# Four alternating grouped-query and multi-head cross-attention layers over four interleaved streams

A Trainium2 kernel in raw Bass, and a series of changes to it. Each change is traced through the code, then its result is given.

Each of `NIT` rounds runs 16 slots, one (stream, layer) item per slot; even slots hold grouped-query items, odd slots multi-head items, and the last layer of stream 3 falls into slot 1 of the next round. Within a slot each engine works on several items at once: the scores and softmax of item `j`, the values of `p = j - 1`, the output projections of `o = j - 2` or `u = j - 3`, and context products for item `j` and later items. PE multiplies high and low half-precision parts into the PSUM buffers `so`, `ring_c`, `ring_t` and `misc`; ScalarE makes most high parts and the exponentials, VectorE most low parts, softmax shift, normalisation and residuals, and GpSimd the rest. SP moves inputs, outputs and the transposes of the probabilities. Engines are ordered only by counting semaphores: `PER_ITEM` gives the increments per item and `at` turns them into the count that a wait must see.

## The inputs

The reference program's inputs, by name, type and shape:

~~~text
x: float32 [64, 128, 128]
ctx_2048: float32 [64, 77, 256]
mask_S_fk1: float32 [128]
mask_S_fk0: float32 [128]
L0_xattn_wq: float32 [128, 128]
L0_xattn_wk: float32 [256, 32]
L0_xattn_wv: float32 [256, 32]
L0_xattn_wo: float32 [128, 128]
L0_xattn_norm_w: float32 [128]
L1_xattn_Wq: float32 [128, 1024]
L1_xattn_Wk: float32 [256, 1024]
L1_xattn_Wv: float32 [256, 1024]
L1_xattn_Wo: float32 [1024, 128]
L1_xattn_bo: float32 [128]
L1_xattn_token_indices_A: int32 [2]
L1_xattn_token_indices_B: int32 [2]
L2_xattn_wq: float32 [128, 128]
L2_xattn_wk: float32 [256, 32]
L2_xattn_wv: float32 [256, 32]
L2_xattn_wo: float32 [128, 128]
L2_xattn_norm_w: float32 [128]
L3_xattn_Wq: float32 [128, 1024]
L3_xattn_Wk: float32 [256, 1024]
L3_xattn_Wv: float32 [256, 1024]
L3_xattn_Wo: float32 [1024, 128]
L3_xattn_bo: float32 [128]
L3_xattn_token_indices_A: int32 [2]
L3_xattn_token_indices_B: int32 [2]
~~~

## The kernel

This version passes the check below. Parts that the changes do not touch are left out, as marked.

~~~python
from contextlib import ExitStack
import numpy as np
import concourse.bass as bass
from concourse import mybir
ALU = mybir.AluOpType
ACT = mybir.ActivationFunctionType
AX_X = mybir.AxisListType.X
F32 = mybir.dt.float32
F16 = mybir.dt.float16
BF16 = mybir.dt.bfloat16
I32 = mybir.dt.int32
P = 128
H = 16
EPS = 1e-5
SUPPRESS = 20.0
STREAMS = 4
LAYERS = 4
SLOTS = STREAMS * LAYERS
PLACES = [0, 3, 8, 11]
ITEMS = [next((st, la, int(2 * st + PLACES[la] >= SLOTS)) for st in range(STREAMS) for la in range(LAYERS)
              if (2 * st + PLACES[la]) % SLOTS == j) for j in range(SLOTS)]
HI, LO = 0, 1
def build(nc, x_d, ctx_d, mask_a_d, mask_b_d, gqa_w, mha_w, out_d):
    B, T, D = x_d.shape
    S, C = ctx_d.shape[1:]
    KC = C // P
    GD = D // H
    KVG = gqa_w[0]["wk"].shape[1] // GD
    R = H // KVG
    INNER = mha_w[0]["Wq"].shape[1]
    MD = INNER // H
    NOC = INNER // P
    HPC = P // MD
    HS = H * S
    BANK = 512
    NIT = B // STREAMS
    TAIL = max(j for j in range(SLOTS) if ITEMS[j][2]) + 4
    assert T == P and D == P and GD * R * 4 == P and HS <= 3 * BANK
    W_GQA = 16.0
    W_M = 16.0
    W_V = 64.0
    W_P = 4096.0
    MHA_SCALE = float(MD) ** -0.5 / W_M
    Y_SCALE = 1.0 / (W_V * W_V)
    SS_MUL = GD * W_GQA ** 4 / D
    SS_ADD = GD * W_GQA ** 4 * EPS
    def stream(j):
        return ITEMS[j % SLOTS][0]
    def layer(j):
        return ITEMS[j % SLOTS][1]
    def is_gqa(j):
        return layer(j) % 2 == 0
    def following(j):
        return j + (3 if is_gqa(j) else 5)
    def m_place(h):
        return h % HPC * NOC + h // HPC
    def round_of(it, j):
        return it + j // SLOTS - ITEMS[j % SLOTS][2]
    def exists(it, j):
        return not isinstance(it, int) or 0 <= round_of(it, j) < NIT
    HEADS_G = BANK // S
    G_CHUNKS = [(h, min(H, h + HEADS_G)) for h in range(0, H, HEADS_G)]
    V_CHUNKS = [(n, n + BANK) for n in range(0, INNER, BANK)]
    HEADS_O = 6
    HALF = H // 2
    gqa_only, mha_only = (1, 0, 1, 0), (0, 1, 0, 1)
    dma = (16,) * 4
    first_only, last_only, each, two = (1, 0, 0, 0), (0, 0, 0, 1), (1, 1, 1, 1), (2, 2, 2, 2)
    NG = len(G_CHUNKS)
    n_ctx = (1, NG) * 2
    n_cv = (0, len(V_CHUNKS)) * 2
    n_o = (1, 2, 1, 2)
    mha_dma = (0, 16, 0, 16)
    PER_ITEM = {
        "q_raw": gqa_only, "q_hi": gqa_only, "q_lo": gqa_only, "kb": gqa_only,
        "ms": gqa_only, "rstd": gqa_only, "sq": gqa_only, "xb": mha_only,
        "s_raw": two, "s_max": two, "s_sub": two, "p_exp": two, "p_hi": two, "p_lo": two,
        "ctx_raw": n_ctx, "ctx_hi": n_ctx, "ctx_lo": n_ctx,
        "cv_raw": n_cv, "cv_hi": n_cv, "cv_lo": n_cv,
        "turned_hi0": dma, "turned_hi1": dma, "turned_lo0": dma, "turned_lo1": dma,
        "ot_raw": gqa_only, "ot_hi": gqa_only, "ot_lo": gqa_only,
        "o_hi": mha_only, "o_lo": mha_only, "turned_o_hi": mha_dma, "turned_o_lo": mha_dma,
        "o_raw": n_o, "o_rcp": two, "o_norm": n_o,
        "yg_raw": gqa_only, "ym_raw": mha_only, "xg_f32": gqa_only, "xg_hi": gqa_only, "xg_lo": gqa_only,
        "xm_f32": mha_only, "xm_hi": mha_only, "xm_lo": mha_only,
        "x_in": first_only, "ct_raw": first_only, "ct_hi": first_only, "ct_lo": first_only,
        "xr_raw": last_only, "xr": last_only, "out": last_only,
    }
    def at(name, it, j, k):
        per = [PER_ITEM[name][ITEMS[n][1]] for n in range(SLOTS)]
        late = [PER_ITEM[name][ITEMS[n][1]] * ITEMS[n][2] for n in range(SLOTS)]
        it, j = it + j // SLOTS, j % SLOTS
        if isinstance(it, int) and it <= 0:
            return sum(per[:j]) - sum(late[:j]) + k if it == 0 else 0
        if isinstance(it, int) and it == NIT:
            return it * sum(per) - sum(late) + sum(late[:j]) + k
        return it * sum(per) - sum(late) + sum(per[:j]) + k
    def chunks(j):
        if is_gqa(j):
            return [(j + 1, "ctx", k) for k in range(NG)]
        return [(j + 1, "ctx", 0)] + [(j, "cv", k) for k in range(len(V_CHUNKS))]
    assert NG == 3 and len(V_CHUNKS) == 2
    def bank_of(j, fam, k):
        return k % 2 if fam == "cv" or not is_gqa(j) else 1
    def bank_before(it, j, fam, k):
# ... lines 106 to 108 left out
        while place >= 0:
            item = order[place][0]
            if exists(it, item) and not (isinstance(it, int) and it * SLOTS + item < 0):
                return order[place]
            place -= 2
        return None
    def x_sem(j, part):
        return ("xg_" if is_gqa(j) else "xm_") + part
    with ExitStack() as ctx:
        def sb(name, shape, dt):
            return ctx.enter_context(nc.sbuf_tensor(name, shape, dt))
        def ps(name, shape):
            return ctx.enter_context(nc.psum_tensor(name, shape, F32))
        def sem(name):
            return ctx.enter_context(nc.semaphore(name))
# ... lines 124 to 134 left out
        def in_arena(width, dt):
            words = width if dt == F32 else (width + 1) // 2
            view = arena[:, taken[0]:taken[0] + words]
            taken[0] += words
            assert taken[0] <= ARENA
            return view if dt == F32 else view.bitcast(dt)[:, 0:width]
# ... lines 141 to 206 left out
        V_COL = KVG * S
        X_IN, Y_GQA = slice(0, T), slice(P, 2 * P)
        X_RES = slice(2 * P, 2 * P + D)
        SS_COL = HS + 64
# ... lines 211 to 229 left out
        NB = len(prep_banks)
        NTQ = NOC // 4
        NTK = NOC * KC // 4
        NMM = H * KC // 4
        PREP = NTQ + NTK + NMM
        block = ctx.enter_context(nc.Block())
        @block.sync
        def _(sp):
# ... lines 238 to 270 left out
            def turn(it, j, part, half):
                x = (HI, LO)[part == "lo"]
                name = f"turned_{part}{half}"
                sp.wait_ge(sems["p_" + part], at("p_" + part, it, j, half + 1))
                sp.nop(nofuse=True)
                if part == "hi" and half == 0 and exists(it, j - 2):
                    sp.wait_ge(sems["o_raw"], at("o_raw", it, j - 2, n_o[layer(j - 2)]))
                    sp.nop(nofuse=True)
                if exists(it, j - 1):
                    sp.wait_ge(sems[name], at(name, it, j - 1, 16))
                    sp.nop(nofuse=True)
                hs = slice(half * HALF, (half + 1) * HALF)
                sp.dma_start(p_t[j % 2][:, x, hs, :], p_s[j % 2][:, x, hs, :].rearrange("p h s -> p (h s)"), transpose=True).then_inc(sems[name], 16)
            def turn_out(it, j):
                for x, part in ((HI, "hi"), (LO, "lo")):
                    sp.wait_ge(sems["o_" + part], at("o_" + part, it, j, 1))
                    sp.nop(nofuse=True)
                    if exists(it, j - 2):
                        sp.wait_ge(sems["ym_raw"], at("ym_raw", it, j - 2, 1))
                        sp.nop(nofuse=True)
                        sp.wait_ge(sems["turned_o_" + part], at("turned_o_" + part, it, j - 2, 16))
                        sp.nop(nofuse=True)
                    sp.dma_start(o_t[:, x, :, :], o_s[:, x, :], transpose=True).then_inc(sems["turned_o_" + part], 16)
            def slot(it, j):
                e, o, u = j + 2, j - 2, j - 3
                more = layer(e) == 0 and exists(it, e) and exists(it + 1, e)
                st, n = stream(e), round_of(it, e) + 1
                if not is_gqa(j) and exists(it, o):
                    turn_out(it, o)
                if more:
                    sp.wait_ge(sems["x_in"], at("x_in", it, e, 1))
                    sp.dma_start(x_nat[st][:, :], x_d[n * STREAMS + st, :, :]).then_inc(load_x[st], 16)
                    sp.wait_ge(sems["ct_raw"], at("ct_raw", it, e, 1))
                    sp.dma_start(ctx_nat[st][:, :], ctx_d[n * STREAMS + st, :, :]).then_inc(load_c[st], 16)
                if exists(it, j):
                    for part in ("hi", "lo"):
                        for half in range(2):
                            turn(it, j, part, half)
                if layer(u) == LAYERS - 1 and exists(it, u):
                    sp.wait_ge(sems["out"], at("out", it, u, 1))
                    sp.dma_start(out_d[round_of(it, u) * STREAMS + stream(u), :, :], y_out[stream(u)][:, :]).then_inc(stored[stream(u)], 16)
            for j in range(-2, SLOTS):
                slot(0, j)
            with sp.Fori(1, NIT - 2) as it:
                for j in range(SLOTS):
                    slot(it, j)
            for j in range(2 * SLOTS):
                slot(NIT - 2 + j // SLOTS, j % SLOTS)
            for j in range(TAIL):
                slot(NIT, j)
            for st in range(STREAMS):
                sp.wait_ge(stored[st], 16 * (NIT + 1))
        @block.gpsimd
        def _(pool):
            pool.memset(ident[:, :], 0.0).then_inc(pool_step, 1)
            pool.wait_ge(pool_step, 1)
# ... lines 327 to 337 left out
            for n in range(2):
                pool.memset(v_gqa[n][:, :, :, :], 0.0).then_inc(pool_step, 1)
                pool.memset(v_mha[n][:, :, :, :], 0.0).then_inc(pool_step, 1)
            for n in range(STREAMS):
                pool.memset(y_out[n][:, :], 0.0).then_inc(stored[n], 16)
            pool.wait_ge(pool_step, 5)
            for n in range(2):
# ... lines 345 to 360 left out
            def slot(it, j):
                par, p, o, e, u = j % 2, j - 1, j - 2, j + 2, j - 3
                if is_gqa(j) and exists(it, j):
                    r = j // 2 % 2
                    pool.wait_ge(sems["ms"], at("ms", it, j, 1))
                    pool.tensor_tensor(rstd[:, r:r + 1], ms[:, r:r + 1], minus_half[:, :], ALU.pow).then_inc(sems["rstd"], 1)
                if is_gqa(o) and exists(it, o):
                    x_parts(it, following(o))
                if exists(it, j):
                    for k in range(2):
                        hs = slice(k * HALF, (k + 1) * HALF)
                        pool.wait_ge(sems["p_hi"], at("p_hi", it, j, k + 1))
                        pool.tensor_tensor(p_s[par][:, LO, hs, 0:S], probs[:, hs, :], p_s[par][:, HI, hs, 0:S], ALU.subtract).then_inc(sems["p_lo"], 1)
                if is_gqa(j):
                    if exists(it, e) and (layer(e) == 0 or exists(it, u)):
                        x_parts(it, e)
                    if exists(it, p):
                        pool.wait_ge(sems["o_hi"], at("o_hi", it, p, 1))
                        pool.tensor_tensor(o_s[:, LO, :], o_n, o_s[:, HI, :], ALU.subtract).then_inc(sems["o_lo"], 1)
# ... lines 380 to 389 left out
        def _(act):
            def high(out, in_, scale):
                return act.activation(out, in_, ACT.Copy, scale=scale)
            def split_out(n):
                act.wait_ge(load_vo, 32 * (n + 1))
                high(wv_m[n][:, HI], st_wv, W_V).then_inc(split_vo, 1)
                high(wo_m[n][:, HI], st_wo, W_V).then_inc(split_vo, 1)
            def fold_high(n):
                for c in range(NMM):
                    k = n * PREP + NTQ + NTK + c
                    act.wait_ge(prep_raw, k + 1)
                    high(m_w[n][:, HI].rearrange("p h k c -> p (h k c)")[:, c * BANK:(c + 1) * BANK], prep_banks[k % NB], W_M).then_inc(prep_hi, 1)
            split_out(0)
            fold_high(0)
            act.wait_ge(load_small, 16 * SMALL_LOADS)
            act.wait_ge(dve_ready, 1)
            for n in range(2):
                high(wq_r[n][:, HI], st_gq[:, n, :].rearrange("p (g a e) -> p g a e", g=KVG, a=1).to_broadcast([P, KVG, 4, R * GD]), W_GQA).then_inc(split_gqa, 1)
                for kc in range(KC):
                    high(wk_r[n][:, HI, kc], st_gk[:, n, kc, :].rearrange("p (g a e) -> p g a e", g=KVG, a=1).to_broadcast([P, KVG, 4 * R, GD]), W_GQA).then_inc(split_gqa, 1)
                high(wv_g[n][:, HI], st_gv[:, n, :, :], W_V).then_inc(split_gqa, 1)
                high(wo_g[n][:, HI], st_go[:, n, :], W_V).then_inc(split_gqa, 1)
            split_out(1)
            fold_high(1)
            def turn_context(it, j):
                act.wait_ge(sems["ct_raw"], at("ct_raw", it, j, 1))
                high(ctx_t[stream(j)][:, HI], ring_t[:, 1, 0:KC * S].rearrange("p (k s) -> p k s", s=S), 1.0).then_inc(sems["ct_hi"], 1)
            def context_chunk(it, j, fam, k):
                b = bank_of(j, fam, k)
                act.wait_ge(sems[fam + "_raw"], at(fam + "_raw", it, j, k + 1))
                if is_gqa(j):
                    if not (isinstance(it, int) and at("kb", it, j, 0) == 0):
                        act.wait_ge(sems["kb"], at("kb", it, j, 0))
                    high(k_rep[:, :, :], ring_c[:, b, 0:KVG * S].rearrange("p (g s) -> p g s", s=S), 1.0)
                    ins = high(v_gqa[j // 2 % 2][0:S, :, HI, 0:GD], ring_c[0:S, b, V_COL:V_COL + KVG * GD].rearrange("p (g d) -> p g d", d=GD), 1.0)
                elif fam == "ctx":
                    h0, h1 = G_CHUNKS[k]
                    ins = high(g_s[:, HI, h0 * S:h1 * S], ring_c[:, b, 0:(h1 - h0) * S], 1.0)
                else:
                    n0, n1 = V_CHUNKS[k]
                    ins = high(v_mha[j // 2 % 2][0:S, HI, n0 // MD:n1 // MD, 0:MD], ring_c[0:S, b, :].rearrange("p (h d) -> p h d", d=MD), 1.0)
                ins.then_inc(sems[fam + "_hi"], 1)
            def exponentials(it, j):
                r = j // 2 % 2
                if is_gqa(j):
                    act.wait_ge(sems["rstd"], at("rstd", it, j, 1))
                if not (isinstance(it, int) and at("p_lo", it, j, 0) == 0):
                    act.wait_ge(sems["p_lo"], at("p_lo", it, j, 0))
                for k in range(2):
                    hs = slice(k * HALF, (k + 1) * HALF)
                    act.wait_ge(sems["s_sub"], at("s_sub", it, j, k + 1))
                    act.activation(probs[:, hs, :], shifted[:, hs, :], ACT.Exp, bias=log_w[:, :],
                                   scale=rstd[:, r:r + 1] if is_gqa(j) else MHA_SCALE).then_inc(sems["p_exp"], 1)
                    act.wait_ge(sems["p_exp"], at("p_exp", it, j, k + 1))
                    if k == 0 and exists(it, j - 2):
                        for name in ("hi0", "hi1", "lo0", "lo1"):
                            act.wait_ge(sems["turned_" + name], at("turned_" + name, it, j - 2, 16))
                    high(p_s[j % 2][:, HI, hs, 0:S], probs[:, hs, :], 1.0).then_inc(sems["p_hi"], 1)
            def slot(it, j):
                c, p, e, u = j + 1, j - 1, j + 2, j - 3
                mine = [a for a in chunks(j) if exists(it, a[0])]
                if is_gqa(j):
                    if exists(it, u) and layer(u) == LAYERS - 1:
                        act.wait_ge(sems["xr_raw"], at("xr_raw", it, u, 1))
                        if exists(it, u - 2) and layer(u - 2) == LAYERS - 1:
                            act.wait_ge(sems["out"], at("out", it, u - 2, 1))
                        if layer(e) == 0 and exists(it, e):
                            act.wait_ge(sems["ct_raw"], at("ct_raw", it, e, 1))
                        high(x_res[:, :], ring_t[:, 1, X_RES], 1.0).then_inc(sems["xr"], 1)
                    if layer(e) == 0 and exists(it, e):
                        turn_context(it, e)
                    for a in mine[:2]:
                        context_chunk(it, *a)
                    if exists(it, j):
                        exponentials(it, j)
                    for a in mine[2:]:
                        context_chunk(it, *a)
                    if exists(it, p):
                        act.wait_ge(sems["o_norm"], at("o_norm", it, p, 2))
                        if exists(it, p - 2):
                            for part in ("hi", "lo"):
                                act.wait_ge(sems["turned_o_" + part], at("turned_o_" + part, it, p - 2, 16))
                        high(o_s[:, HI, :], o_n, 1.0).then_inc(sems["o_hi"], 1)
                    return
                if exists(it, c):
                    context_chunk(it, c, "ctx", 0)
                if exists(it, j):
                    exponentials(it, j)
                if exists(it, c):
                    act.wait_ge(sems["q_raw"], at("q_raw", it, c, 1))
                    high(q_rep[:, :, :], ring_t[:, 1, :].rearrange("p (g t) -> p g t", t=T), 1.0).then_inc(sems["q_hi"], 1)
                if exists(it, j):
                    context_chunk(it, j, "cv", 0)
                if exists(it, p):
                    act.wait_ge(sems["ot_raw"], at("ot_raw", it, p, 1))
                    high(o_tg[:, HI, :], ring_t[:, 0, 0:T], 1.0).then_inc(sems["ot_hi"], 1)
                if exists(it, j):
                    context_chunk(it, j, "cv", 1)
            for j in range(-2, SLOTS):
                slot(0, j)
            with act.Fori(1, NIT - 1) as it:
                for j in range(SLOTS):
                    slot(it, j)
# ... lines 493 to 497 left out
        def _(dve):
            def low(out, in_, scale, hi):
                return dve.scalar_tensor_tensor(out=out, in0=in_, scalar=scale, in1=hi, op0=ALU.mult, op1=ALU.subtract)
            steps = [0]
            def step(ins):
                steps[0] += 1
                ins.then_inc(dve_step, 1)
                dve.wait_ge(dve_step, steps[0])
            def turned_weights(n):
                for c in range(NTQ + NTK):
# ... lines 508 to 510 left out
                    o = (c if c < NTQ else c - NTQ) * BANK
                    dve.tensor_copy(dst[:, o:o + BANK], prep_banks[k % NB]).then_inc(prep_free, 1)
            def fold_low(n):
                for c in range(NMM):
# ... lines 515 to 519 left out
            def split_out(n):
                dve.wait_ge(split_vo, 2 * (n + 1))
                low(wv_m[n][:, LO], st_wv, W_V, wv_m[n][:, HI]).then_inc(vo_free, 1)
                low(wo_m[n][:, LO], st_wo, W_V, wo_m[n][:, HI]).then_inc(vo_free, 1)
# ... lines 524 to 561 left out
            def split_gqa_weights():
                NSPLIT = 3 + KC
# ... lines 564 to 587 left out
            def turn_context(it, j):
                st = stream(j)
                dve.wait_ge(sems["ct_hi"], at("ct_hi", it, j, 1))
                low(ctx_t[st][:, LO], ring_t[:, 1, 0:KC * S].rearrange("p (k s) -> p k s", s=S), 1.0, ctx_t[st][:, HI]).then_inc(sems["ct_lo"], 1)
            def context_chunk(it, j, fam, k):
                b = bank_of(j, fam, k)
                dve.wait_ge(sems[fam + "_hi"], at(fam + "_hi", it, j, k + 1))
                if is_gqa(j):
                    raw = ring_c[:, b, 0:KVG * S].rearrange("p (g s) -> p g s", s=S)
                    v = v_gqa[j // 2 % 2]
                    low(k_rep[32:64], raw[32:64], 1.0, k_rep[32:64])
                    low(k_rep[96:128], raw[96:128], 1.0, k_rep[96:128])
                    ins = low(v[0:S, :, LO, 0:GD], ring_c[0:S, b, V_COL:V_COL + KVG * GD].rearrange("p (g d) -> p g d", d=GD), 1.0, v[0:S, :, HI, 0:GD])
                elif fam == "ctx":
                    h0, h1 = G_CHUNKS[k]
                    ins = low(g_s[:, LO, h0 * S:h1 * S], ring_c[:, b, 0:(h1 - h0) * S], 1.0, g_s[:, HI, h0 * S:h1 * S])
                else:
                    n0, n1 = V_CHUNKS[k]
                    v, hs = v_mha[j // 2 % 2], slice(n0 // MD, n1 // MD)
                    ins = low(v[0:S, LO, hs, 0:MD], ring_c[0:S, b, :].rearrange("p (h d) -> p h d", d=MD), 1.0, v[0:S, HI, hs, 0:MD])
                ins.then_inc(sems[fam + "_lo"], 1)
            def spread_keys(it, j):
                dve.wait_ge(sems["ctx_lo"], at("ctx_lo", it, j, 1))
                for r in range(R):
                    ins = dve.tensor_scalar(k_bd[:, :, r, :], k_rep[:, :, :], head_mask[:, r:r + 1], None, ALU.mult)
                ins.then_inc(sems["kb"], 1)
            def normalise(it, j, k):
                dve.wait_ge(sems["o_raw"], at("o_raw", it, j, k + 1))
                if is_gqa(j):
                    o = so_flat[:, 0:H * 2 * (GD + 1)].rearrange("p (h a d) -> p h a d", a=2, d=GD + 1)
                    r = den_r[:, 0:H].unsqueeze(2)
                    dst, width = o_ng[:, :].rearrange("p (h d) -> p h d", d=GD), [P, H, GD]
                    den = o[:, :, HI, GD:GD + 1]
                    dve.reciprocal(r, den)
                    dve.tensor_copy(dst, o[:, :, LO, 0:GD]).then_inc(sems["o_rcp"], 1)
                    dve.wait_ge(sems["o_rcp"], at("o_rcp", it, j, 1))
                    dve.tensor_tensor(dst, dst, o[:, :, HI, 0:GD], ALU.add).then_inc(sems["o_rcp"], 1)
                    dve.wait_ge(sems["o_rcp"], at("o_rcp", it, j, 2))
                    dve.tensor_tensor(dst, dst, r.to_broadcast(width), ALU.mult).then_inc(sems["o_norm"], 1)
                    return
                else:
                    b0, nb, nh = ((0, 2, HEADS_O), (2, 1, H - 2 * HEADS_O))[k]
                    o = so[:, b0:b0 + nb, 0:nh * (MD + 1)].rearrange("p b (h d) -> p b h d", d=MD + 1)
                    h0 = b0 * HEADS_O
                    r = den_r[:, h0:h0 + nb * nh].rearrange("p (b h a) -> p b h a", h=nh, a=1)
                    dst = o_n[:, h0 * MD:(h0 + nb * nh) * MD].rearrange("p (b h d) -> p b h d", h=nh, d=MD)
                    num, den, width = o[:, :, :, 0:MD], o[:, :, :, MD:MD + 1], [P, nb, nh, MD]
                    if k == 0 and exists(it, j - 2):
                        dve.wait_ge(sems["o_lo"], at("o_lo", it, j - 2, 1))
                dve.reciprocal(r, den).then_inc(sems["o_rcp"], 1)
                dve.wait_ge(sems["o_rcp"], at("o_rcp", it, j, k + 1))
                dve.tensor_tensor(dst, num, r.to_broadcast(width), ALU.mult).then_inc(sems["o_norm"], 1)
            def first_x(it, j):
                dve.wait_ge(sems["x_in"], at("x_in", it, j, 1))
                dve.tensor_copy(x_f[stream(j)][:, :], ring_t[:, 0, X_IN]).then_inc(sems["xg_f32"], 1)
            def finish(it, p):
                st = stream(p)
                if is_gqa(p):
                    dve.wait_ge(sems["yg_raw"], at("yg_raw", it, p, 1))
                else:
                    dve.wait_ge(sems["ym_raw"], at("ym_raw", it, p, 1))
                if layer(p) == LAYERS - 1:
                    dve.wait_ge(sems["xr"], at("xr", it, p, 1))
                    dve.wait_ge(stored[st], 16 * (round_of(it, p) + 1))
                    dve.scalar_tensor_tensor(out=y_out[st][:, :], in0=misc[:, 0:D], scalar=Y_SCALE, in1=x_res[:, :],
                                             op0=ALU.mult, op1=ALU.add).then_inc(sems["out"], 1)
                    return
                y, base = ring_t[:, 0, Y_GQA], x_f[st]
                if not is_gqa(p):
                    dve.wait_ge(sems["xb"], at("xb", it, p, 1))
                    y, base = misc[:, 0:T], x_b[st]
                dve.scalar_tensor_tensor(out=x_f[st][:, :], in0=y, scalar=Y_SCALE, in1=base[:, :],
                                         op0=ALU.mult, op1=ALU.add).then_inc(sems[x_sem(following(p), "f32")], 1)
            def softmax_shift(it, j):
                r = j // 2 % 2
                halves = [slice(k * HALF, (k + 1) * HALF) for k in range(2)]
                for k, hs in enumerate(halves):
                    dve.wait_ge(sems["s_raw"], at("s_raw", it, j, k + 1))
                    if is_gqa(j) and k == 0:
                        dve.tensor_scalar(ms[:, r:r + 1], so_flat[:, SS_COL:SS_COL + 1], SS_MUL, SS_ADD, ALU.mult, ALU.add).then_inc(sems["ms"], 1)
                    dve.tensor_reduce(row_max[:, hs], s_view[:, hs, :], AX_X, ALU.max).then_inc(sems["s_max"], 1)
                for k, hs in enumerate(halves):
                    dve.wait_ge(sems["s_max"], at("s_max", it, j, k + 1))
                    if k == 0 and not (isinstance(it, int) and at("p_exp", it, j, 0) == 0):
                        dve.wait_ge(sems["p_exp"], at("p_exp", it, j, 0))
                    dve.tensor_tensor(shifted[:, hs, :], s_view[:, hs, :], row_max[:, hs].unsqueeze(2).to_broadcast([P, HALF, S]),
                                      ALU.subtract).then_inc(sems["s_sub"], 1)
            def slot(it, j):
                c, p, o, e, u = j + 1, j - 1, j - 2, j + 2, j - 3
                mine = [a for a in chunks(j) if exists(it, a[0])]
                if exists(it, j):
                    softmax_shift(it, j)
                if is_gqa(j):
                    if exists(it, o):
                        finish(it, o)
                    if layer(e) == 0 and exists(it, e):
                        first_x(it, e)
                        turn_context(it, e)
                    for a in mine[:2]:
                        context_chunk(it, *a)
                    if exists(it, p):
                        normalise(it, p, 0)
                        normalise(it, p, 1)
                    for a in mine[2:]:
                        context_chunk(it, *a)
                    if exists(it, u):
                        finish(it, u)
                    return
                if exists(it, c):
                    context_chunk(it, c, "ctx", 0)
                    spread_keys(it, c)
                if exists(it, p):
                    normalise(it, p, 0)
                if exists(it, c):
                    dve.wait_ge(sems["q_hi"], at("q_hi", it, c, 1))
                    low(q_rep[64:128], ring_t[64:128, 1, :].rearrange("p (g t) -> p g t", t=T), 1.0, q_rep[64:128]).then_inc(sems["q_lo"], 1)
                if exists(it, j):
                    context_chunk(it, j, "cv", 0)
                if exists(it, p):
                    dve.wait_ge(sems["ot_hi"], at("ot_hi", it, p, 1))
                    low(o_tg[:, LO, :], ring_t[:, 0, 0:T], 1.0, o_tg[:, HI, :]).then_inc(sems["ot_lo"], 1)
                if exists(it, j):
                    context_chunk(it, j, "cv", 1)
            for j in range(-2, SLOTS):
                slot(0, j)
            with dve.Fori(1, NIT - 1) as it:
                for j in range(SLOTS):
                    slot(it, j)
            for j in range(SLOTS):
                slot(NIT - 1, j)
# ... lines 718 to 720 left out
        def _(pe):
            def split_product(out, terms):
                passes = [(a[x], b[y]) for a, b in terms for x, y in ((HI, HI), (HI, LO), (LO, HI))]
                for n, (a, b) in enumerate(passes):
                    ins = pe.matmul(out, a, b, start=(n == 0), stop=(n == len(passes) - 1))
                return ins
            def hl(f):
                return f(HI), f(LO)
# ... lines 729 to 754 left out
            pe.wait_ge(consts_pool, CONSTS)
            pe.wait_ge(dve_ready, 1 + 2 * (KVG + KC * KVG + 2))
            pe.wait_ge(dve_step, DVE_STEPS)
            def turn_context(it, j):
                st = stream(j)
                pe.wait_ge(load_c[st], 16 * (round_of(it, j) + 1))
                for kc in range(KC):
                    ins = pe.transpose(ring_t[:, 1, kc * S:(kc + 1) * S], ctx_nat[st][:, kc * P:(kc + 1) * P], ident[0:S, 0:S])
                ins.then_inc(sems["ct_raw"], 1)
            def turn_x(it, j):
                st = stream(j)
                pe.wait_ge(load_x[st], 16 * (round_of(it, j) + 1))
                pe.transpose(ring_t[:, 0, X_IN], x_nat[st][:, :], ident[:, :]).then_inc(sems["x_in"], 1)
            def context_chunk(it, j, fam, k):
                st, n = stream(j), layer(j) // 2
                b = bank_of(j, fam, k)
                if layer(j) == 0:
                    pe.wait_ge(sems["ct_lo"], at("ct_lo", it, j, 1))
                if last := bank_before(it, j, fam, k):
                    item, prev, i = last
                    pe.wait_ge(sems[prev + "_lo"], at(prev + "_lo", it, item, i + 1))
                ct = ctx_t[st]
                if is_gqa(j):
                    for g in range(KVG):
                        split_product(ring_c[:, b, g * S:(g + 1) * S],
                                      [(hl(lambda i: wk_r[n][:, i, kc, g].rearrange("p a d -> p (a d)")), hl(lambda i: ct[:, i, kc, :]))
                                       for kc in range(KC)])
                    ins = split_product(ring_c[0:S, b, V_COL:V_COL + KVG * GD],
                                        [(hl(lambda i: ct[:, i, kc, :]), hl(lambda i: wv_g[n][:, i, kc, :])) for kc in range(KC)])
                elif fam == "ctx":
                    h0, h1 = G_CHUNKS[k]
                    for h in range(h0, h1):
                        ins = split_product(ring_c[:, b, (h - h0) * S:(h - h0 + 1) * S],
                                            [(hl(lambda i: m_w[n][:, i, m_place(h), kc, :]), hl(lambda i: ct[:, i, kc, :])) for kc in range(KC)])
                else:
                    n0, n1 = V_CHUNKS[k]
                    ins = split_product(ring_c[0:S, b, :],
                                        [(hl(lambda i: ct[:, i, kc, :]), hl(lambda i: wv_m[n][:, i, kc, n0:n1])) for kc in range(KC)])
                ins.then_inc(sems[fam + "_raw"], 1)
            def values(it, j, k):
                if k == 0:
                    if not is_gqa(j):
                        pe.wait_ge(sems["cv_lo"], at("cv_lo", it, j, len(V_CHUNKS)))
                    else:
                        pe.wait_ge(sems["ctx_lo"], at("ctx_lo", it, j, 1))
                for part in ("hi", "lo"):
                    pe.wait_ge(sems[f"turned_{part}{k}"], at(f"turned_{part}{k}", it, j, 16))
                for h in range(k * HALF, (k + 1) * HALF):
                    if is_gqa(j):
                        v, o = v_gqa[j // 2 % 2][:, h // R], h * 2 * (GD + 1)
                        pe.matmul(so_flat[:, o:o + 2 * (GD + 1)], p_t[j % 2][:, HI, h, :], v[:, :, :].rearrange("p a d -> p (a d)"), start=True, stop=False)
                        ins = pe.matmul(so_flat[:, o:o + GD + 1], p_t[j % 2][:, LO, h, :], v[:, HI, :], start=False, stop=True)
                    else:
                        o = (h % HEADS_O) * (MD + 1)
                        out, v = so[:, h // HEADS_O, o:o + MD + 1], hl(lambda i: v_mha[j // 2 % 2][:, i, h, :])
                        ins = split_product(out, [(hl(lambda i: p_t[j % 2][:, i, h, :]), v)])
                    if h == H - 1 or (h == 2 * HEADS_O - 1 and not is_gqa(j)):
                        ins.then_inc(sems["o_raw"], 1)
            def turn_o(it, j):
                pe.wait_ge(sems["o_norm"], at("o_norm", it, j, 1))
                pe.transpose(ring_t[:, 0, 0:T], o_ng[:, :], ident[:, :]).then_inc(sems["ot_raw"], 1)
            def output(it, j):
                n = layer(j) // 2
                if is_gqa(j):
                    pe.wait_ge(sems["ot_lo"], at("ot_lo", it, j, 1))
                    split_product(ring_t[:, 0, Y_GQA], [(hl(lambda i: wo_g[n][:, i, :]), hl(lambda i: o_tg[:, i, :]))]).then_inc(sems["yg_raw"], 1)
                    return
                if exists(it, j - 2):
                    name, item = ("out", j - 2) if layer(j - 2) == LAYERS - 1 else ("xg_f32", following(j - 2))
                    pe.wait_ge(sems[name], at(name, it, item, 1))
                for part in ("hi", "lo"):
                    pe.wait_ge(sems["turned_o_" + part], at("turned_o_" + part, it, j, 16))
                terms = [(hl(lambda i: wo_m[n][:, i, c, :]), hl(lambda i: o_t[:, i, c, :])) for c in range(NOC)]
                if layer(j) == LAYERS - 1:
                    terms = [(b, a) for a, b in terms]
                split_product(misc[:, 0:P], terms).then_inc(sems["ym_raw"], 1)
            def scores(it, j):
                st, n = stream(j), layer(j) // 2
                if exists(it, j - 2):
                    pe.wait_ge(sems["o_norm"], at("o_norm", it, j - 2, n_o[layer(j - 2)]))
                if is_gqa(j):
                    pe.wait_ge(sems["sq"], at("sq", it, j, 1))
                    pe.matmul(so_flat[:, SS_COL:SS_COL + 1], x_sq[st][:, :], ones[:, :], start=True, stop=True)
                    pe.wait_ge(sems["kb"], at("kb", it, j, 1))
                    pe.wait_ge(sems["q_lo"], at("q_lo", it, j, 1))
                    kb = k_bd[:, :, :, :].rearrange("p g r s -> p (g r s)")
                    for g in range(KVG):
                        a = g * R * S
                        while a < (g + 1) * R * S:
                            e = min((g + 1) * R * S, (a // BANK + 1) * BANK)
                            ins = pe.matmul(so_flat[:, a:e], q_rep[:, g, :], kb[:, a:e], start=True, stop=True)
                            a = e
                    ins.then_inc(sems["s_raw"], 2)
                else:
                    pe.wait_ge(sems["xm_lo"], at("xm_lo", it, j, 1))
                    pe.wait_ge(sems["ctx_lo"], at("ctx_lo", it, j, len(G_CHUNKS)))
                    ind = bias_r[n][:, :, :].rearrange("p h s -> p (h s)")
                    for a in range(0, HS, BANK):
                        if a == 2 * BANK:
                            ins.then_inc(sems["s_raw"], 1)
                        e = min(HS, a + BANK)
                        pe.matmul(so_flat[:, a:e], bias_l[:, :], ind[:, a:e], start=True, stop=False)
                        for x, y in ((HI, HI), (HI, LO), (LO, HI)):
                            ins = pe.matmul(so_flat[:, a:e], x_s[st][:, x, :], g_s[:, y, a:e], start=False, stop=(x == LO))
                    ins.then_inc(sems["s_raw"], 1)
            def queries(it, j):
                st, n = stream(j), layer(j) // 2
                pe.wait_ge(sems["xg_lo"], at("xg_lo", it, j, 1))
                for g in range(KVG):
                    ins = split_product(ring_t[:, 1, g * T:(g + 1) * T],
                                        [(hl(lambda i: wq_r[n][:, i, g].rearrange("p a d -> p (a d)")), hl(lambda i: x_s[st][:, i, :]))])
                ins.then_inc(sems["q_raw"], 1)
            def slot(it, j):
                c, p, o, e, u = j + 1, j - 1, j - 2, j + 2, j - 3
                mine = [a for a in chunks(j) if exists(it, a[0])]
                if exists(it, j):
                    scores(it, j)
                if is_gqa(j):
                    if exists(it, o):
                        pe.wait_ge(sems["ot_lo"], at("ot_lo", it, o, 1))
                    if exists(it, u) and layer(u) == LAYERS - 1:
                        pe.wait_ge(sems["xb"], at("xb", it, u, 1))
                        if exists(it, u - 2) and layer(u - 2) == LAYERS - 1:
                            pe.wait_ge(sems["xr"], at("xr", it, u - 2, 1))
                        pe.transpose(ring_t[:, 1, X_RES], x_b[stream(u)][:, :], ident[:, :]).then_inc(sems["xr_raw"], 1)
                    if layer(e) == 0 and exists(it, e):
                        turn_x(it, e)
                        turn_context(it, e)
                    for a in mine[:1]:
                        context_chunk(it, *a)
                    if exists(it, o):
                        output(it, o)
                    for a in mine[1:2]:
                        context_chunk(it, *a)
                else:
                    if exists(it, c):
                        context_chunk(it, c, "ctx", 0)
                    if exists(it, j):
                        context_chunk(it, j, "cv", 0)
                if exists(it, p):
                    if exists(it, j):
                        pe.wait_ge(sems["s_sub"], at("s_sub", it, j, 2))
                    values(it, p, 0)
                    values(it, p, 1)
                if is_gqa(j):
                    for a in mine[2:]:
                        context_chunk(it, *a)
                    if exists(it, u):
                        output(it, u)
                    return
                if exists(it, c):
                    if exists(it, j - 4) and layer(j - 4) == LAYERS - 1:
                        pe.wait_ge(sems["xr"], at("xr", it, j - 4, 1))
                    queries(it, c)
                if exists(it, j):
                    context_chunk(it, j, "cv", 1)
                if exists(it, p):
                    turn_o(it, p)
            for j in range(-2, SLOTS):
                slot(0, j)
            with pe.Fori(1, NIT - 1) as it:
                for j in range(SLOTS):
                    slot(it, j)
            for j in range(SLOTS):
# ... lines 919 to 921 left out
CONSTS = 15
ARENA = 11484
SMALL_LOADS = 20
DVE_STEPS = 52
_GQA = ("wq", "wk", "wv", "wo", "norm_w")
_MHA = {"Wq": "Wq", "Wk": "Wk", "Wv": "Wv", "Wo": "Wo", "bo": "bo",
        "tok_a": "token_indices_A", "tok_b": "token_indices_B"}
def kernel(**inputs):
# ... lines 930 to 932 left out
    from concourse.bass_utils import run_bass_kernel_spmd as _run
    nc = _bacc.Bacc("TRN2", target_bir_lowering=False, num_devices=1)
    arrays = {}
    def given(name):
        a = _np.ascontiguousarray(inputs[name])
        arrays[f"in_{name}_dram"] = a
        return nc.dram_tensor(f"in_{name}_dram", a.shape, _mybir.dt.from_np(a.dtype), kind="ExternalInput").ap()
# ... lines 940 to 943 left out
    out = nc.dram_tensor("out_0_dram", x.shape, _mybir.dt.float32, kind="ExternalOutput").ap()
# ... lines 945 to 948 left out
~~~

## The check

Each version is built for the chip and then run in the instruction-level simulator with its race detector on. The run must end, and the outputs must be finite and agree with the reference within bounds. A version can fail by a data race (a PSUM bank conflict among them), a semaphore race, a deadlock, NaN or inf, wrong values, a read of memory that it has not written, or a refusal by the build. The simulator fills memory that was never written with NaN and refuses most reads of bytes that still belong to an earlier tile.

## Change 1, to the kernel above

~~~diff
--- before.py
+++ after.py
@@ -71,10 +71,13 @@
     n_cv = (0, len(V_CHUNKS)) * 2
     n_o = (1, 2, 1, 2)
     mha_dma = (0, 16, 0, 16)
+    whole = [h for h in (BANK // S, 2 * BANK // S, H)]
+    MAX_STEPS = {True: [(0, H)], False: list(zip([0] + whole[:2], whole))}
+    n_s = (1, 3, 1, 3)
     PER_ITEM = {
         "q_raw": gqa_only, "q_hi": gqa_only, "q_lo": gqa_only, "kb": gqa_only,
         "ms": gqa_only, "rstd": gqa_only, "sq": gqa_only, "xb": mha_only,
-        "s_raw": two, "s_max": two, "s_sub": two, "p_exp": two, "p_hi": two, "p_lo": two,
+        "s_raw": n_s, "s_max": n_s, "s_sub": two, "p_exp": two, "p_hi": two, "p_lo": two,
         "ctx_raw": n_ctx, "ctx_hi": n_ctx, "ctx_lo": n_ctx,
         "cv_raw": n_cv, "cv_hi": n_cv, "cv_lo": n_cv,
         "turned_hi0": dma, "turned_hi1": dma, "turned_lo0": dma, "turned_lo1": dma,
@@ -302,13 +305,13 @@
                     sp.dma_start(x_nat[st][:, :], x_d[n * STREAMS + st, :, :]).then_inc(load_x[st], 16)
                     sp.wait_ge(sems["ct_raw"], at("ct_raw", it, e, 1))
                     sp.dma_start(ctx_nat[st][:, :], ctx_d[n * STREAMS + st, :, :]).then_inc(load_c[st], 16)
+                if layer(u) == LAYERS - 1 and exists(it, u):
+                    sp.wait_ge(sems["out"], at("out", it, u, 1))
+                    sp.dma_start(out_d[round_of(it, u) * STREAMS + stream(u), :, :], y_out[stream(u)][:, :]).then_inc(stored[stream(u)], 16)
                 if exists(it, j):
                     for part in ("hi", "lo"):
                         for half in range(2):
                             turn(it, j, part, half)
-                if layer(u) == LAYERS - 1 and exists(it, u):
-                    sp.wait_ge(sems["out"], at("out", it, u, 1))
-                    sp.dma_start(out_d[round_of(it, u) * STREAMS + stream(u), :, :], y_out[stream(u)][:, :]).then_inc(stored[stream(u)], 16)
             for j in range(-2, SLOTS):
                 slot(0, j)
             with sp.Fori(1, NIT - 2) as it:
@@ -440,6 +443,8 @@
                     act.wait_ge(sems["s_sub"], at("s_sub", it, j, k + 1))
                     act.activation(probs[:, hs, :], shifted[:, hs, :], ACT.Exp, bias=log_w[:, :],
                                    scale=rstd[:, r:r + 1] if is_gqa(j) else MHA_SCALE).then_inc(sems["p_exp"], 1)
+                for k in range(2):
+                    hs = slice(k * HALF, (k + 1) * HALF)
                     act.wait_ge(sems["p_exp"], at("p_exp", it, j, k + 1))
                     if k == 0 and exists(it, j - 2):
                         for name in ("hi0", "hi1", "lo0", "lo1"):
@@ -451,18 +456,16 @@
                 if is_gqa(j):
                     if exists(it, u) and layer(u) == LAYERS - 1:
                         act.wait_ge(sems["xr_raw"], at("xr_raw", it, u, 1))
-                        if exists(it, u - 2) and layer(u - 2) == LAYERS - 1:
-                            act.wait_ge(sems["out"], at("out", it, u - 2, 1))
                         if layer(e) == 0 and exists(it, e):
                             act.wait_ge(sems["ct_raw"], at("ct_raw", it, e, 1))
                         high(x_res[:, :], ring_t[:, 1, X_RES], 1.0).then_inc(sems["xr"], 1)
                     if layer(e) == 0 and exists(it, e):
                         turn_context(it, e)
-                    for a in mine[:2]:
+                    for a in mine[:1]:
                         context_chunk(it, *a)
                     if exists(it, j):
                         exponentials(it, j)
-                    for a in mine[2:]:
+                    for a in mine[1:]:
                         context_chunk(it, *a)
                     if exists(it, p):
                         act.wait_ge(sems["o_norm"], at("o_norm", it, p, 2))
@@ -683,22 +686,22 @@
                     if layer(e) == 0 and exists(it, e):
                         first_x(it, e)
                         turn_context(it, e)
-                    for a in mine[:2]:
+                    for a in mine[:1]:
                         context_chunk(it, *a)
+                    if exists(it, u):
+                        finish(it, u)
                     if exists(it, p):
                         normalise(it, p, 0)
                         normalise(it, p, 1)
-                    for a in mine[2:]:
+                    for a in mine[1:]:
                         context_chunk(it, *a)
-                    if exists(it, u):
-                        finish(it, u)
                     return
                 if exists(it, c):
                     context_chunk(it, c, "ctx", 0)
-                    spread_keys(it, c)
                 if exists(it, p):
                     normalise(it, p, 0)
                 if exists(it, c):
+                    spread_keys(it, c)
                     dve.wait_ge(sems["q_hi"], at("q_hi", it, c, 1))
                     low(q_rep[64:128], ring_t[64:128, 1, :].rearrange("p (g t) -> p g t", t=T), 1.0, q_rep[64:128]).then_inc(sems["q_lo"], 1)
                 if exists(it, j):
@@ -884,8 +887,8 @@
                         context_chunk(it, *a)
                     if exists(it, o):
                         output(it, o)
-                    for a in mine[1:2]:
-                        context_chunk(it, *a)
+                    if exists(it, u):
+                        output(it, u)
                 else:
                     if exists(it, c):
                         context_chunk(it, c, "ctx", 0)
@@ -897,10 +900,8 @@
                     values(it, p, 0)
                     values(it, p, 1)
                 if is_gqa(j):
-                    for a in mine[2:]:
+                    for a in mine[1:]:
                         context_chunk(it, *a)
-                    if exists(it, u):
-                        output(it, u)
                     return
                 if exists(it, c):
                     if exists(it, j - 4) and layer(j - 4) == LAYERS - 1:
~~~

This change gives `s_raw` and `s_max` per-item counts from `n_s`, runs both `Exp` halves before the `p_hi` copies, drops ScalarE's `out` wait, and reorders stores, context chunks, `output`, `finish` and `spread_keys`. Two things are to be checked: whether `x_res` is rewritten only after `finish` has read it, and whether the `s_raw` and `s_max` increments in `scores` and `softmax_shift` match `n_s`.

ScalarE writes `x_res` in an even slot for item `u`, and `finish(it, u)` on VectorE reads it. VectorE, whose queue is strict FIFO, now issues `finish(it, u)` before `normalise(it, p, 0)` and `normalise(it, p, 1)`. Before its last copy of that slot ScalarE runs `act.wait_ge(sems["o_norm"], at("o_norm", it, p, 2))`. The write for item `u + 2` comes two slots on, and `u + 2` is `p`, so the wait exists wherever that write does. `x_res` is safe.

`n_s` counts 1 for a grouped-query item, yet `scores` still ends one with `ins.then_inc(sems["s_raw"], 2)`. In round 0, item 0 brings `s_raw` to 2. Item 1 is late and counts 3 - 3, so item 2 has base 1 and its first wait asks for 2, already reached.

VectorE's last tie to PE is `ot_hi`, behind `turn_o` of item 0. PE's next matmul writes `so_flat[:, SS_COL:SS_COL + 1]` for item 2, and VectorE reads that column for `ms` with nothing between them. The `s_max` waits are short too, but stand later in `softmax_shift`.

Verdict: it fails with a data race.

Result: the version failed with a data race.

~~~text
PsumBankConflict: PSUM bank conflict (core 0): DVE READ(so) and the earlier PE WRITE(so) both use PSUM bank 2, partitions 0-31, and nothing orders them: the earlier instruction is PE instruction #243 and engine DVE is only synchronized with PE instructions through #242. Two engines may not access one 2048-byte PSUM bank within the same 32-partition quadrant at the same time, reads included and whether or not their bytes overlap (here partitions 0-127 on PE and 0-127 on DVE): the bank is one single-ported RAM per partition and the hardware does not arbitrate. On trn2 the NEFF runs to completion and NRT reports TRAINIUM_NC_ERROR_TYPE_PSUM_COLLISION (NRT_EXEC_COMPLETED_WITH_ERR, code 1004), a colliding read can return corrupted data and a colliding Activation or DVE write is mostly dropped; measured for every pairing of a PE write, an Activation read or write and a DVE read or write in one block, clean across quadrants and across banks. Order the two with a semaphore wait, or put them on different banks. (neuron-cc's scheduler fences such pairs, in a pass concourse does not run; Tile serializes the accesses to each PSUM bank.)
[cut]
~~~

## Change 2, to the kernel above

~~~diff
--- before.py
+++ after.py
@@ -302,13 +302,13 @@
                     sp.dma_start(x_nat[st][:, :], x_d[n * STREAMS + st, :, :]).then_inc(load_x[st], 16)
                     sp.wait_ge(sems["ct_raw"], at("ct_raw", it, e, 1))
                     sp.dma_start(ctx_nat[st][:, :], ctx_d[n * STREAMS + st, :, :]).then_inc(load_c[st], 16)
+                if layer(u) == LAYERS - 1 and exists(it, u):
+                    sp.wait_ge(sems["out"], at("out", it, u, 1))
+                    sp.dma_start(out_d[round_of(it, u) * STREAMS + stream(u), :, :], y_out[stream(u)][:, :]).then_inc(stored[stream(u)], 16)
                 if exists(it, j):
                     for part in ("hi", "lo"):
                         for half in range(2):
                             turn(it, j, part, half)
-                if layer(u) == LAYERS - 1 and exists(it, u):
-                    sp.wait_ge(sems["out"], at("out", it, u, 1))
-                    sp.dma_start(out_d[round_of(it, u) * STREAMS + stream(u), :, :], y_out[stream(u)][:, :]).then_inc(stored[stream(u)], 16)
             for j in range(-2, SLOTS):
                 slot(0, j)
             with sp.Fori(1, NIT - 2) as it:
@@ -451,8 +451,6 @@
                 if is_gqa(j):
                     if exists(it, u) and layer(u) == LAYERS - 1:
                         act.wait_ge(sems["xr_raw"], at("xr_raw", it, u, 1))
-                        if exists(it, u - 2) and layer(u - 2) == LAYERS - 1:
-                            act.wait_ge(sems["out"], at("out", it, u - 2, 1))
                         if layer(e) == 0 and exists(it, e):
                             act.wait_ge(sems["ct_raw"], at("ct_raw", it, e, 1))
                         high(x_res[:, :], ring_t[:, 1, X_RES], 1.0).then_inc(sems["xr"], 1)
~~~

This change moves the sync engine's store of `y_out` ahead of the `turn` calls in its slot and removes ScalarE's wait on `out` before it writes `x_res`. Two things are to be checked: whether the `out` increment for `u` can arrive without any `turn` of item `j`, and whether `x_res` is rewritten only after `finish` of item `u - 2` has read it.

`finish(it, u)` increments `out` after `ym_raw` from `output(it, u)`, and both stand last in their even slot. Before them PE waits for `turned_` of `j - 1` in `values` and `turned_o_` of `u`; `exponentials(it, j)` waits for `turned_` of `j - 2`. None names a `turn` of `j`, so the moved store cannot block itself.

`finish(it, u)` reads `x_res`, and ScalarE writes it for `u + 2` two slots later. In a full round ScalarE runs `exponentials` in the odd slot between, whose `s_sub` wait is met by VectorE work behind that `finish`.

In the drain, `it = NIT`, items 2 and 3 do not exist. ScalarE's last wait on VectorE in slot 2 is `o_norm` of item 1, which VectorE makes before `finish(it, -1)`. That `finish` increments only `out`, now awaited by SP's store and by `output(it, 1)`, which PE issues behind the slot 4 transpose. The transpose raises `xr_raw` without it, so ScalarE overwrites `x_res` for item 1 while `finish(it, -1)` may still be reading it.

Verdict: it fails with a data race.

Result: the version failed with a data race.

~~~text
RaceCondition: Single-core race (core 0)
WRITE(x_res) without proper synchronization with prior op READ(x_res) which is DVE instruction #4464, but this WRITE is only synchronized with DVE instructions through #4463.
Prior Instruction I-6403 : DVE TensorScalarPtr wait:S[stored2]>=256 out=[dt.float32@y_out2_set:[[128, 128], [1, 128]]] in=[dt.float32@misc_set:[[512, 128], [1, 128]], 0.000244140625, dt.float32@x_res_set:[[128, 128], [1, 128]]] op0=AluOpType.mult reverse0=False op1=AluOpType.add reverse1=False apply_transpose=False is_tensor_scalar_addr=False is_scalar_tensor_tensor=True is_tensor_tensor_scan=False negate_second_output=False  update:S[out]++1
[cut]
~~~

## Change 3, to the kernel above

~~~diff
--- before.py
+++ after.py
@@ -302,13 +302,13 @@
                     sp.dma_start(x_nat[st][:, :], x_d[n * STREAMS + st, :, :]).then_inc(load_x[st], 16)
                     sp.wait_ge(sems["ct_raw"], at("ct_raw", it, e, 1))
                     sp.dma_start(ctx_nat[st][:, :], ctx_d[n * STREAMS + st, :, :]).then_inc(load_c[st], 16)
+                if layer(u) == LAYERS - 1 and exists(it, u):
+                    sp.wait_ge(sems["out"], at("out", it, u, 1))
+                    sp.dma_start(out_d[round_of(it, u) * STREAMS + stream(u), :, :], y_out[stream(u)][:, :]).then_inc(stored[stream(u)], 16)
                 if exists(it, j):
                     for part in ("hi", "lo"):
                         for half in range(2):
                             turn(it, j, part, half)
-                if layer(u) == LAYERS - 1 and exists(it, u):
-                    sp.wait_ge(sems["out"], at("out", it, u, 1))
-                    sp.dma_start(out_d[round_of(it, u) * STREAMS + stream(u), :, :], y_out[stream(u)][:, :]).then_inc(stored[stream(u)], 16)
             for j in range(-2, SLOTS):
                 slot(0, j)
             with sp.Fori(1, NIT - 2) as it:
@@ -440,6 +440,8 @@
                     act.wait_ge(sems["s_sub"], at("s_sub", it, j, k + 1))
                     act.activation(probs[:, hs, :], shifted[:, hs, :], ACT.Exp, bias=log_w[:, :],
                                    scale=rstd[:, r:r + 1] if is_gqa(j) else MHA_SCALE).then_inc(sems["p_exp"], 1)
+                for k in range(2):
+                    hs = slice(k * HALF, (k + 1) * HALF)
                     act.wait_ge(sems["p_exp"], at("p_exp", it, j, k + 1))
                     if k == 0 and exists(it, j - 2):
                         for name in ("hi0", "hi1", "lo0", "lo1"):
@@ -451,18 +453,16 @@
                 if is_gqa(j):
                     if exists(it, u) and layer(u) == LAYERS - 1:
                         act.wait_ge(sems["xr_raw"], at("xr_raw", it, u, 1))
-                        if exists(it, u - 2) and layer(u - 2) == LAYERS - 1:
-                            act.wait_ge(sems["out"], at("out", it, u - 2, 1))
                         if layer(e) == 0 and exists(it, e):
                             act.wait_ge(sems["ct_raw"], at("ct_raw", it, e, 1))
                         high(x_res[:, :], ring_t[:, 1, X_RES], 1.0).then_inc(sems["xr"], 1)
                     if layer(e) == 0 and exists(it, e):
                         turn_context(it, e)
-                    for a in mine[:2]:
+                    for a in mine[:1]:
                         context_chunk(it, *a)
                     if exists(it, j):
                         exponentials(it, j)
-                    for a in mine[2:]:
+                    for a in mine[1:]:
                         context_chunk(it, *a)
                     if exists(it, p):
                         act.wait_ge(sems["o_norm"], at("o_norm", it, p, 2))
@@ -683,15 +683,15 @@
                     if layer(e) == 0 and exists(it, e):
                         first_x(it, e)
                         turn_context(it, e)
-                    for a in mine[:2]:
+                    for a in mine[:1]:
                         context_chunk(it, *a)
+                    if exists(it, u):
+                        finish(it, u)
                     if exists(it, p):
                         normalise(it, p, 0)
                         normalise(it, p, 1)
-                    for a in mine[2:]:
+                    for a in mine[1:]:
                         context_chunk(it, *a)
-                    if exists(it, u):
-                        finish(it, u)
                     return
                 if exists(it, c):
                     context_chunk(it, c, "ctx", 0)
@@ -884,8 +884,8 @@
                         context_chunk(it, *a)
                     if exists(it, o):
                         output(it, o)
-                    for a in mine[1:2]:
-                        context_chunk(it, *a)
+                    if exists(it, u):
+                        output(it, u)
                 else:
                     if exists(it, c):
                         context_chunk(it, c, "ctx", 0)
@@ -897,10 +897,8 @@
                     values(it, p, 0)
                     values(it, p, 1)
                 if is_gqa(j):
-                    for a in mine[2:]:
+                    for a in mine[1:]:
                         context_chunk(it, *a)
-                    if exists(it, u):
-                        output(it, u)
                     return
                 if exists(it, c):
                     if exists(it, j - 4) and layer(j - 4) == LAYERS - 1:
~~~

This change stores `y_out` before the `turn` calls, runs both `Exp` halves before the `p_hi` copies, drops ScalarE's `out` wait, and moves `output` and `finish` of `u` earlier and the second context chunk later. Two things are to be checked: whether the new orders on all engines leave no cycle of waits, and whether `x_res` is rewritten only after `finish` of `u - 2` has read it.

In an even slot PE now issues `scores`, any transposes, chunk 0, `output(it, o)`, `output(it, u)`, `values` of `p`, then chunks 1 and 2. `output(it, u)` needs `turned_o_` of `u`, started by SP in slot `j - 1`, and `finish` of `u - 2` from slot `j - 2`. `finish(it, u)` needs that `ym_raw` and, in the last layer, `xr`, ScalarE's first copy of the slot. `values` needs `turned_` and `cv_lo` of `j - 1`, both from the slot before, and `s_sub` of `j`, VectorE's first work. So SP's `out` wait needs no `turn` of `j`. Both `s_sub` increments come without `p_hi` of `j`, and all engines take chunks in order 0, 1, 2. No wait points at work queued behind it.

VectorE issues `finish(it, u)` before both `normalise` calls for `p`, and the Trainium skill's PSUM page states that its queue is strict FIFO. Before its last copy of the slot ScalarE waits for `at("o_norm", it, p, 2)`. The `x_res` write for `u + 2` follows two slots later, and `u + 2` is `p`. The wait therefore exists wherever that write does, the drain's item 1 included.

Verdict: it passes the check.

Result: the version passed the check.

## Change 4, to the kernel above

~~~diff
--- before.py
+++ after.py
@@ -71,6 +71,9 @@
     n_cv = (0, len(V_CHUNKS)) * 2
     n_o = (1, 2, 1, 2)
     mha_dma = (0, 16, 0, 16)
+    whole = [h for h in (BANK // S, 2 * BANK // S, H)]
+    MAX_STEPS = {True: [(0, H)], False: list(zip([0] + whole[:2], whole))}
+    n_s = (1, 3, 1, 3)
     PER_ITEM = {
         "q_raw": gqa_only, "q_hi": gqa_only, "q_lo": gqa_only, "kb": gqa_only,
         "ms": gqa_only, "rstd": gqa_only, "sq": gqa_only, "xb": mha_only,
@@ -302,13 +305,13 @@
                     sp.dma_start(x_nat[st][:, :], x_d[n * STREAMS + st, :, :]).then_inc(load_x[st], 16)
                     sp.wait_ge(sems["ct_raw"], at("ct_raw", it, e, 1))
                     sp.dma_start(ctx_nat[st][:, :], ctx_d[n * STREAMS + st, :, :]).then_inc(load_c[st], 16)
+                if layer(u) == LAYERS - 1 and exists(it, u):
+                    sp.wait_ge(sems["out"], at("out", it, u, 1))
+                    sp.dma_start(out_d[round_of(it, u) * STREAMS + stream(u), :, :], y_out[stream(u)][:, :]).then_inc(stored[stream(u)], 16)
                 if exists(it, j):
                     for part in ("hi", "lo"):
                         for half in range(2):
                             turn(it, j, part, half)
-                if layer(u) == LAYERS - 1 and exists(it, u):
-                    sp.wait_ge(sems["out"], at("out", it, u, 1))
-                    sp.dma_start(out_d[round_of(it, u) * STREAMS + stream(u), :, :], y_out[stream(u)][:, :]).then_inc(stored[stream(u)], 16)
             for j in range(-2, SLOTS):
                 slot(0, j)
             with sp.Fori(1, NIT - 2) as it:
~~~

This change defines `whole`, `MAX_STEPS` and `n_s` ahead of `PER_ITEM`, and moves the sync engine's store of `y_out` ahead of the `turn` calls in its slot. Two things are to be checked: whether the `s_raw` and `s_max` entries of `PER_ITEM` still match their increments, and whether the `out` increment for `u` can arrive without any `turn` of item `j`.

`PER_ITEM` still gives `two` for `s_raw` and `s_max`, nothing in the diff reads `n_s` or `MAX_STEPS`, and `whole` is read by `MAX_STEPS` alone. A grouped-query item ends `scores` with `ins.then_inc(sems["s_raw"], 2)`. A multi-head item adds 1 when `a == 2 * BANK` and 1 at the end. `softmax_shift` raises `s_max` once for each of two halves. Each item makes two of both, as `at` counts.

`out` for `u` comes from `finish(it, u)`, which waits for `ym_raw` of `u`, for `xr` of `u` and for `stored` of the previous round, or in round 0 of the memset. `ym_raw` comes from `output(it, u)`, which needs `turned_o_` of `u`, started by `turn_out` in SP's slot `j - 1`. Ahead of it on PE, `values` needs `turned_` of `j - 1`, also started in that slot.

On ScalarE, `exponentials(it, j)` waits for `turned_` of `j - 2`. No wait on the path to `out` names a transpose of item `j`; the first reader of those is `values` in PE's slot `j + 1`, behind `output(it, u)`. SP's wait is met and the `turn` calls follow it.

Verdict: it passes the check.

Result: the version passed the check.
